# A change to a kernel

A Trainium2 kernel in raw Bass. Each change is traced through the code before it is run; then its result is given, and at the end why.

## The inputs

From the reference program:

~~~python
kernel_name = 'mk_conv_preact_d2_conv_nchw64_25e247'
~~~

The reference program's inputs, by name, type and shape:

~~~text
x: float32 [16, 64, 112, 112]
L0_conv_conv_w: float32 [4, 64, 64, 3, 3]
L0_conv_att_w1: float32 [16, 64]
L0_conv_att_w2: float32 [4, 16]
L1_conv_w1: float32 [2, 4, 16, 16]
L1_conv_w2: float32 [2, 4, 16, 16]
L1_conv_b1: float32 [2, 4, 16]
L1_conv_b2: float32 [2, 4, 16]
~~~

## The kernel

This version passes the check below. Parts that the changes do not touch are left out, as marked.

~~~python
import concourse.bass as bass
from concourse import mybir
from contextlib import ExitStack
import numpy as np
B, C, H, W = 16, 64, 112, 112
NEXP = 4
HID = 16
HW = H * W
PC = 32
UNITS = C // PC
TURN = 4
HALF = H // 2
GROUP_N = 2 * HW
WP = W + 2
ROWS = 8
NCONV = H // ROWS
TAPS = 9 * C
NS1 = PC // 2
JG = 2
NG = W // (4 * JG)
NB = 3
ZW = NB * H
RW = NB * HALF
EG = 4
NE = PC // EG
CH = 8
NCH = HALF // CH
CK = CH * W
RG = 4
NR = PC // 2 // RG
RB = NB * 64
TLC = 8
NTL = PC // TLC
LW = 128
SPILL = LW - W
S5 = 5.0
EPS = 1e-5
def _constants():
# ... lines 39 to 45 left out
    def matrix(f):
        n, p = H, (len(f) - 1) // 2
        m = np.zeros((n, n))
        for o in range(n):
            for t, v in enumerate(f):
                k = o + t - p
                k = -1 - k if k < 0 else (2 * n - 1 - k if k >= n else k)
                m[k, o] += v
        return m
    H0, H1, G0, G1 = (matrix(f) for f in (h0, h1, g0, g1))
    P = H0 @ G0
    def split(m):
        hi = m.astype(np.float16)
        return hi, (m - hi.astype(np.float64)).astype(np.float16)
# ... lines 60 to 91 left out
    c["m1s"] = np.concatenate([np.repeat(np.tile(m1[hp].reshape(2, 4), (PC, 1)), PC, 1) for hp in (0, 1)], 1)
    c["m1s"] = np.tile(c["m1s"], (2, 1)).astype(np.float32)
# ... lines 94 to 106 left out
    c["gsel"] = np.tile(gs, (1, UNITS))
    c["half"] = np.full((128, 1), -0.5, np.float32)
    return c, dict(mix=float(h0.sum() * h1.sum()), hh=float(h1.sum() ** 2), low=float((h0.sum() * g0.sum()) ** 2))
CONSTS, SUMS = _constants()
def dynconv_dtcwt_kernel(nc, A, out):
    fp32, fp16 = mybir.dt.float32, mybir.dt.float16
    ALU, ACT, AX = mybir.AluOpType, mybir.ActivationFunctionType, mybir.AxisListType
    ctx = ExitStack()
    with ctx:
        def sb(name, shape, dt):
            return ctx.enter_context(nc.sbuf_tensor(name, shape, dt))
# ... lines 118 to 124 left out
        m2w = sb("m2w", [128, UNITS, 2, 128], fp16)
# ... lines 126 to 134 left out
        T = sb("T", [H, 2, 2, W // 2, PC, 2], fp16)
# ... lines 136 to 138 left out
        TL = TLw[:, :, 0:PC * W].rearrange("p a (c w) -> p a c w", w=W)
        Y2w = sb("Y2", [128, 4 * PC * W + SPILL], fp16)
        Y2 = Y2w[:, 0:4 * PC * W].rearrange("p (a b c w) -> p a b c w", a=2, b=2, c=PC)
        x0 = Y2w[:].bitcast(fp32)[:, 0:HALF * W]
        Y1w = sb("Y1", [128, 2 * PC * W + SPILL], fp16)
        Y1 = Y1w[:, 0:2 * PC * W].rearrange("p (a c w) -> p a c w", a=2, c=PC)
        squares = Y1w[0:W, :].bitcast(fp32)
        sq = squares[:, 0:2 * ROWS * C].rearrange("p (s n) -> p s n", s=2)
        acc = squares[:, 2 * ROWS * C:3 * ROWS * C]
        ZN, RN = 2 * JG * ZW, 2 * JG * NB * HALF
        zr = sb("zr", [128, ZN + RN], fp32)
        Z = zr[:, 0:ZN].bitcast(fp16).rearrange("p (s d j n) -> p s d j n", s=2, d=2, j=JG)
        rt = zr[:, ZN:ZN + RN].rearrange("p (j b i) -> p j b i", j=2 * JG, b=NB)
        cw = zr[:, 0:(NEXP - 1) * TAPS]
        R = sb("R", [128, 2, 2, 2 * JG, RB], fp16)
        lt = sb("lt", [H, RG, H], fp32)
        RP = sb("RP", [H, 2, PC // 2, H], fp16)
        Iw = sb("I", [W, 2, 4 * EG * H + SPILL], fp16)
        bias_parts = Iw[0:64, 0, 0:4 * EG * H].rearrange("p (g h) -> p g h", h=H)
        I = Iw[:, :, 0:4 * EG * H].rearrange("p s (a c l h) -> p s a c l h", a=2, c=EG, l=2)
        O = sb("O", [H, 2, EG, W], fp32)
        wc = sb("wc", [128, TAPS], fp32)
# ... lines 161 to 178 left out
        LOG, MX, NMX, SUM, RSUM, EXPD, AW = (sm[:, 10:14], sm[:, 14:15], sm[:, 15:16], sm[:, 16:17], sm[:, 17:18],
                                             sm[:, 20:24], sm[:, 24:28])
        TM = sm[:, 9:10]
        PS = ctx.enter_context(nc.psum_tensor("PS", [128, 8, 512], fp32))
        names = """weights_in stats_in consts_in bst_done pads setup_chain bias_image bias_hi bias_rest bias_lo bias_rows chunk_norm chunk_hi chunk_lo
            a_chain groups pow0 att1 logits expd
            conv_done x1_lo sq_done acc_done x1_last x1_sum sums_done group_sums m0_diag g_chain pow1 scale_row
            shift_sums s1_done t_hi t_lo s2_done z_hi z_lo m1_done r_full r_hi r_lo m2_full m2_done y2_hi y_hi y_lo
            rp_full rp_hi rp_lo tl_done i1_done i_hi i_lo f_done o_ready""".split()
        S = {n: ctx.enter_context(nc.semaphore(n)) for n in names}
        xc_in = [ctx.enter_context(nc.semaphore(f"xc_in{s}")) for s in range(2)]
        xs_in = [ctx.enter_context(nc.semaphore(f"xs_in{s}")) for s in range(2)]
        cw_in = ctx.enter_context(nc.semaphore("cw_in"))
        x0_in = [ctx.enter_context(nc.semaphore(f"x0_in{q}")) for q in range(NCH)]
        o_out = [ctx.enter_context(nc.semaphore(f"o_out{s}")) for s in range(2)]
        block = ctx.enter_context(nc.Block())
        def bands(slot, part):
            return R[:, slot, part, :, :].rearrange("p j (b n) -> p j b n", b=NB)[:, :, :, 0:HALF]
        xin = A["x"].rearrange("b c (f n) -> b f c n", f=2)
        outv = out.rearrange("b c h w -> b h c w")
        A_MOMENTS, A_VARIANCE, A_POOLED, A_HIDDEN, A_LOGITS, A_LINKS = 2, 6, 8, 9, 12, 22
        G_SUMS, G_POW, G_SCALES, G_BIAS, G_ROWS, G_LINKS, N_SETUP = 1, 5, 9, 11, 13, 15, 6
        S1_BANKS, I_BANKS, F_BANKS = (2, 3, 4, 6), (0, 2), (4, 5)
        NEXT_BANKS = (7, 6)
        Y_BANKS, Y_FIRST = ((4, 7), (5, 6)), 3
        Z_BANKS, Z_SECOND = 0, 6
        SPLIT = NE // 2
        RP_STEPS, TL_FIRST = (4, 7, 10, 12), 3
        XS_CHUNKS = (NCH - NCH // 2, NCH // 2)
        def y_banks(g):
            return Y_BANKS[g % 2 if g >= Y_FIRST else 0]
        def next_steps(e):
            return range(2 * e + 1 + (e > 3), 2 * e + 3 + (e >= 3))
        def pairs(first, last, body, unroll=2, skip=0):
            for t in range(skip, (last - first) // unroll):
                for o in range(unroll):
                    body(t * unroll + (first + o), o, t)
        def straight(first, last, body, unroll=2):
            for i in range(first, last):
                body(i, (i - first) % unroll, (i - first) // unroll)
        @block.sync
        def _(sp):
            def load_chunk(n, q):
                for f in range(2):
                    c0 = (q % NCH) * CK
                    sp.dma_start(xc[64 * f:64 * f + 64, q % 2, :],
                                 xin[bass.ds(n, 1), f, :, c0:c0 + CK].rearrange("a c n -> (a c) n"))\
                      .then_inc(xc_in[q % 2], 16)
            def first_loads_of(n, nn):
                for q in range(2):
                    sp.wait_ge(S["chunk_lo"], nn * NCH - 1 + q)
                    sp.nop(nofuse=True)
                    load_chunk(n, q)
            def measure_loads(n, nn):
                for q in range(2, NCH + 2):
                    sp.wait_ge(S["bst_done"], nn * 2 * NCH + 2 * (q - 1))
                    sp.nop(nofuse=True)
                    load_chunk(n, q)
            def stack_rows(q):
                for part in range(2):
                    for f in range(2):
                        r0 = 1 + f * HALF + q * CH
                        sp.dma_start(xs[64 * part:64 * part + 64, r0:r0 + CH, :],
                                     xring[64 * f:64 * f + 64, q % 2, part, :, :]).then_inc(xs_in[q % 2], 16)
            def stack_pairs(q):
                for odd in range(2):
                    for f in range(2):
                        m0 = (f * HALF + q * CH) // 2 + 1 - odd
                        sp.dma_start(xp[64 * odd:64 * odd + 64, m0:m0 + CH // 2, :],
                                     xring[64 * f:64 * f + 64, q % 2, 0, 1 - odd:CH:2, :]).then_inc(xs_in[q % 2], 16)
            def load_experts():
                sp.dma_start(cw, A["cw"][:, 0:(NEXP - 1) * TAPS]).then_inc(cw_in, 16)
            def store_and_split(n, u, p, after, later, nn):
                if p == 1:
                    sp.wait_ge(S["m1_done"], (u + 1) * NG)
                    sp.wait_ge(S["r_lo"], (u + 1) * NG)
                    load_experts()
                def store(e):
                    sp.wait_ge(S["o_ready"], u * NE + e + 1)
                    sp.dma_start(outv[bass.ds(n, 1), :, e * EG + p * PC:(e + 1) * EG + p * PC, :].rearrange("a h c w -> (a h) c w"),
                                 O[:, e % 2, :, :]).then_inc(o_out[e % 2], 16)
                store(0)
                for e in range(1, NE):
                    store(e)
                    if p == 1 and e == NE - 2:
                        first_loads_of(later, nn + 1)
                    q = p * SPLIT + (e - 1) // 2
                    if q >= NCH:
                        continue
                    if e % 2:
                        sp.wait_ge(S["chunk_lo"], nn * NCH + q + 1)
                        if q + 2 < NCH:
                            load_chunk(after, NCH + q + 2)
                        stack_rows(q)
                    if e % 2 == 0 or e == NE - 1:
                        stack_pairs(q)
            for s in range(2):
                sp.sem_inc(o_out[s], 16)
            sp.dma_start(xc[:, 0, 0:512], A["m1raw"]).then_inc(S["weights_in"], 16)
            sp.dma_start(rt[:, :, :, :].rearrange("p a b c -> p (a b c)")[:, 0:256], A["m2raw"]).then_inc(S["weights_in"], 16)
            for name in first_loads:
                sp.dma_start(k[name][:], A[name]).then_inc(S["weights_in"], 16)
            for q in range(NCH):
                for f in range(2):
                    sp.dma_start(x0[64 * f:64 * f + 64, q * CK:(q + 1) * CK], xin[0, f, :, q * CK:(q + 1) * CK])\
                      .then_inc(x0_in[q], 16)
            for name in stat_loads:
                sp.dma_start(k[name][:], A[name]).then_inc(S["stats_in"], 16)
            for name in late_loads:
# ... lines 288 to 313 left out
        def _(pe):
            mm = nc.tensor.matmul
            HI_LO = ((0, 0), (0, 1), (1, 0))
            def x1_channel(part, ch):
                return x1w[0:W, bass.ds((part * C + ch) * H, LW)]
            def group_moments(nn):
                pe.wait_ge(S["a_chain"], nn * A_LINKS + A_MOMENTS)
                mm(PS[:, 5, 0:2], k["selg"][:], sm[:, 0:2], start=True, stop=True)
                mm(PS[:, 5, 2:3], k["selc"][:], sm[:, 0:1], start=True, stop=True).then_inc(S["groups"], 1)
            def attention_hidden(nn):
                pe.wait_ge(S["a_chain"], nn * A_LINKS + A_POOLED)
                pe.nop(nofuse=True)
                mm(PS[0:HID, 5, 4:5], k["aw1"][:], POOL[0:C, :], start=True, stop=True).then_inc(S["att1"], 1)
            def attention_logits(nn):
                pe.wait_ge(S["a_chain"], nn * A_LINKS + A_HIDDEN)
                mm(PS[:, 5, 8:8 + NEXP], hb, k["aw2"][:], start=True, stop=True).then_inc(S["logits"], 1)
# ... lines 330 to 358 left out
            def row_step(u, g, used=None, banks=Z_BANKS, lo_wait=None):
# ... lines 360 to 362 left out
                for part in range(2):
                    if part and lo_wait is not None:
                        pe.wait_ge(S["t_lo"], lo_wait)
                    for jp in range(JG):
# ... lines 367 to 376 left out
            def mix1(u, p, g, slot, reuse):
                pe.wait_ge(S["z_hi"], u * NG + g + 1)
                if reuse:
                    pe.wait_ge(S["r_full"], u * NG + g)
                for n, (dpart, wpart, hp) in enumerate((d, w, q) for d, w in HI_LO for q in range(2)):
                    if n == 4:
                        pe.wait_ge(S["z_lo"], u * NG + g + 1)
                    for jj in range(2):
                        r = slice(64 * jj, 64 * jj + 64)
                        mv = Z[r, slot, dpart, :, :].rearrange("p j (b q i) -> p j b q i", b=NB, q=2)[:, :, :, hp, :]
                        i = mm(PS[:, 2 + jj, 0:JG * RW], m1w[r, p, hp, wpart, :], mv, start=(n == 0), stop=(n == 5))
                i.then_inc(S["m1_done"], 1)
            def mix2(u, p, g, slot):
                banks = y_banks(g)
                pe.wait_ge(S["r_hi"], u * NG + g + 1)
                if g != 0 and g != Y_FIRST:
                    used = g - 1 if g < Y_FIRST else g - 2
                    pe.wait_ge(S["y_hi"], u * NG + used + 1)
                    pe.wait_ge(S["y_lo"], u * NG + used + 1)
                def halves(dpart, wpart):
                    for jj in range(2 * JG):
                        o1 = PS[:, banks[1], 0:256].rearrange("p (c w) -> p c w", w=4 * JG)[:, :, 2 * jj:2 * jj + 2]
                        for hp in range(2):
                            i = mm(o1[64 * hp:64 * hp + 64], R[:, slot, dpart, jj, 0:64], m2w[:, p, wpart, 64 * hp:64 * hp + 64],
                                   start=(jj == 0 and dpart + wpart == 0), stop=(jj == 2 * JG - 1 and dpart == 1),
                                   skip_group_check=True)
                    return i
                def full(dpart, wpart):
                    for jj in range(2 * JG):
                        o2 = PS[:, banks[0], :].rearrange("p (q w) -> p q w", w=4 * JG)[:, :, 2 * jj:2 * jj + 2]
                        i = mm(o2, R[:, slot, dpart, jj, 64:192], m2w[:, p, wpart, :],
                               start=(jj == 0 and dpart + wpart == 0), stop=(jj == 2 * JG - 1 and dpart == 1),
                               skip_group_check=True)
                    return i
                full(0, 0)
                full(0, 1)
                pe.wait_ge(S["r_lo"], u * NG + g + 1)
                i = full(1, 0)
                i.then_inc(S["m2_full"], 1)
# ... lines 416 to 419 left out
            def rows_low(u, e):
                if e >= 2:
                    pe.wait_ge(S["i_hi"], u * NE + e - 1)
                    pe.wait_ge(S["i_lo"], u * NE + e - 1)
                if e % (NE // NR) == 0:
                    pe.wait_ge(S["rp_hi"], u * NR + e // (NE // NR) + 1)
                    pe.wait_ge(S["rp_lo"], u * NR + e // (NE // NR) + 1)
                for c in range(EG):
                    a, ch = 224 * (c % 2), e * EG + c
                    for n, (dpart, f) in enumerate(HI_LO):
                        mm(PS[:, I_BANKS[e % 2] + c // 2, a:a + 112], TLw[:, dpart, bass.ds(ch * W, LW)], RP[:, f, ch // 2, :],
                           start=(c % 2 == 0 and n == 0), stop=False, skip_group_check=True)
# ... lines 432 to 444 left out
            def cols_residual(u, p, e):
                if e >= 2:
                    pe.wait_ge(S["o_ready"], u * NE + e - 1)
                bank = F_BANKS[e % 2]
                for c in range(EG):
                    ch = p * PC + e * EG + c
                    mm(PS[:, bank, 112 * c:112 * c + 112], x1w[:, bass.ds(ch * H, LW)], k["irest"][:], start=(c == 0), stop=False,
                       skip_group_check=True)
                    mm(PS[:, bank, 112 * c:112 * c + 112], x1_channel(1, ch), k["irest"][0:W, :], start=False, stop=False,
                       skip_group_check=True)
            def cols_bands(u, e):
                pe.wait_ge(S["i_hi"], u * NE + e + 1)
                pe.wait_ge(S["i_lo"], u * NE + e + 1)
                for c in range(EG):
                    for dpart, band, f in ((0, 0, 0), (0, 0, 112), (1, 0, 0), (0, 1, 224), (1, 1, 224)):
                        n0 = ((dpart * EG + c) * 2 + band) * H
                        i = mm(PS[:, F_BANKS[e % 2], 112 * c:112 * c + 112], Iw[:, e % 2, n0:n0 + LW],
                               k["icol"][:, f:f + 112], start=False,
                               stop=(band == 1 and dpart == 1 and c == EG - 1), skip_group_check=True)
                i.then_inc(S["f_done"], 1)
            def shift_sums(nn):
                pe.wait_ge(S["g_chain"], nn * G_LINKS + G_SCALES)
                for p in range(UNITS):
                    for n, (dpart, wpart, hp) in enumerate((d, w, q) for d, w in HI_LO for q in range(2)):
                        i = mm(PS[:, 5, 2 * C + p:2 * C + p + 1], m1w[0:64, p, hp, wpart, :], shift16[0:64, dpart, p:p + 1],
                               start=(n == 0), stop=(n == 5), skip_group_check=True)
                i.then_inc(S["shift_sums"], 1)
            def mixing(u, p, sums, early, between, small_read):
                if p == 0:
                    sums()
                    pe.wait_ge(S["t_hi"], (u + 1) * NS1)
                    row_step(u, 0, lo_wait=(u + 1) * NS1)
                row_step(u, 1, banks=Z_SECOND)
                mix1(u, p, 0, 0, False)
                row_step(u, 2, 1)
                mix1(u, p, 1, 1, True)
                early()
                for g in range(3, NG):
                    row_step(u, g, g)
                    if g - 3 == Y_FIRST:
                        small_read()
                    mix2(u, p, g - 3, (g - 3) % 2)
                    if g - 3 == 1:
                        between()
                    mix1(u, p, g - 1, (g - 1) % 2, True)
                mix2(u, p, NG - 3, (NG - 3) % 2)
                mix1(u, p, NG - 1, (NG - 1) % 2, True)
                pe.wait_ge(S["tl_done"], (u + 1) * NTL)
                pe.wait_ge(S["z_lo"], (u + 1) * NG)
                rows_low(u, 0)
                mix2(u, p, NG - 2, 0)
                mix2(u, p, NG - 1, 1)
                pe.wait_ge(S["r_full"], (u + 1) * NG)
                rows_low(u, 1)
                pe.wait_ge(S["y_hi"], u * NG + NG - 1)
                pe.wait_ge(S["y_lo"], u * NG + NG - 1)
                pe.wait_ge(S["bias_rows"], 16 * 4 * EG)
                cols_residual(u, p, 0)
                if p == 0:
                    column_step(u + 1, 1, 0, NEXT_BANKS[0], 0)
# ... lines 505 to 535 left out
            def chunk_in(n, q):
                pe.wait_ge(xs_in[q % 2], n * (128 * XS_CHUNKS[q % 2]) + 128 * (q // 2 + 1))
            def first_bank(n):
                pe.wait_ge(S["a_chain"], (n + 1) * A_LINKS)
                chunk_in(n, 0)
                chunk_in(n, 1)
                conv_bank(0, 0)
# ... lines 543 to 557 left out
                def conv(kk, o, t):
                    pe.wait_ge(S["x1_sum"], b * NCONV + kk - 1)
                    conv_bank(kk, o)
# ... lines 561 to 586 left out
                def scale_row():
                    pe.wait_ge(S["g_chain"], b * G_LINKS + G_ROWS)
                    mm(PS[:, 5, C:2 * C], ones32[0:C, :], gd[:, :, :].rearrange("p a g -> p (a g)"), start=True,
                       stop=True).then_inc(S["scale_row"], 1)
                def next_moments():
                    pe.wait_ge(S["g_chain"], (b + 1) * G_LINKS)
                    group_moments(b + 1)
# ... lines 594 to 606 left out
        def _(act):
            copy = nc.scalar.copy
            def conv(b, kk, slot, reuse, last=False):
                act.wait_ge(S["conv_done"], b * NCONV + kk + 1)
                hi = copy(x1[:, 0, :, bass.ds(kk * ROWS, ROWS)], PS[0:W, 6 + slot, :].rearrange("p (r c) -> p c r", r=ROWS))
                if last:
                    hi.then_inc(S["x1_last"], 1)
                    act.wait_ge(S["x1_lo"], (b + 1) * NCONV)
                if reuse:
                    act.wait_ge(S["acc_done"], b * NCONV + kk - 1)
                nc.scalar.activation(sq[:, slot, :], PS[0:W, 6 + slot, :], ACT.Square).then_inc(S["sq_done"], 1)
            def t_hi(u, s, bank):
                act.wait_ge(S["s1_done"], u * NS1 + s + 1)
                copy(T[:, 0, :, :, bass.ds(s * 2, 2), :].rearrange("p l v c q -> p (l v) (c q)"),
                     PS[0:H, bank, 0:448].rearrange("p (n m) -> p n m", m=4)).then_inc(S["t_hi"], 1)
            def z_hi(u, p, g, slot, reuse=True, banks=Z_BANKS):
                act.wait_ge(S["s2_done"], u * NG + g + 1)
                if reuse:
                    act.wait_ge(S["m1_done"], u * NG + g - 1)
                nc.scalar.activation(Z[:, slot, 0, :, :], PS[:, banks:banks + JG, 0:ZW], ACT.Copy,
                                     scale=scol[:, p:p + 1]).then_inc(S["z_hi"], 1)
            def r_full(u, p, g, reuse=True):
                act.wait_ge(S["m1_done"], u * NG + g + 1)
                if reuse:
                    act.wait_ge(S["r_lo"], u * NG + g)
                for i, c0, c1 in ((0, 0, 2 * HALF), (1, 2 * HALF, NB * HALF)):
                    ins = nc.scalar.activation(rt[:, :, :, :].rearrange("p (j q) b i -> p q j (b i)", j=JG)[:, :, :, c0:c1],
                                               PS[:, 2:4, 0:JG * RW].rearrange("p q (j n) -> p q j n", j=JG)[:, :, :, c0:c1],
                                               ACT.Relu, bias=b1s[:, i, p:p + 1])
                ins.then_inc(S["r_full"], 1)
            def y_hi(u, g, banks):
                act.wait_ge(S["m2_full"], u * NG + g + 1)
                w = bass.ds(g * (4 * JG), 4 * JG)
                copy(Y2[:, 0, :, :, w], PS[:, banks[0], :].rearrange("p (q c w) -> p q c w", q=2, w=4 * JG))\
                    .then_inc(S["y2_hi"], 1)
                act.wait_ge(S["m2_done"], u * NG + g + 1)
                copy(Y1[:, 0, :, w], PS[:, banks[1], 0:256].rearrange("p (c w) -> p c w", w=4 * JG))\
                    .then_inc(S["y_hi"], 1)
            def rp_hi(u, r):
                act.wait_ge(S["rp_full"], u * NR + r + 1)
                copy(RP[:, 0, bass.ds(r * RG, RG), :].rearrange("p g h -> p (g h)"), lt[:].rearrange("p g h -> p (g h)"))\
                    .then_inc(S["rp_hi"], 1)
            def i_hi(u, e):
                act.wait_ge(S["i1_done"], u * NE + e + 1)
                if e >= 2:
                    act.wait_ge(S["f_done"], u * NE + e - 1)
                copy(I[:, e % 2, 0, :, :, :].rearrange("p (a c) l h -> p a (c l h)", a=2),
                     PS[0:W, I_BANKS[e % 2]:I_BANKS[e % 2] + 2, 0:448])\
                    .then_inc(S["i_hi"], 1)
            def ring_hi(nn, q, slot, source, stacked):
                act.wait_ge(S["chunk_norm"], nn * NCH + q + 1)
                if stacked is not None:
                    act.wait_ge(xs_in[slot], (nn * XS_CHUNKS[slot] + stacked) * 128)
                copy(xring[:, slot, 0, :, 1:1 + W], source.rearrange("p (r w) -> p r w", r=CH))\
                    .then_inc(S["chunk_hi"], 1)
            def mixing(u, p, biased):
                z_hi(u, p, 0, 0, False)
                z_hi(u, p, 1, 1, False, Z_SECOND)
                if p == 0:
                    biased()
                r_full(u, p, 0, False)
                for g in range(2, NG):
                    z_hi(u, p, g, g % 2)
                    if g >= 3:
                        y_hi(u, g - 3, y_banks(g - 3))
                    r_full(u, p, g - 1)
                    if g - 1 in RP_STEPS:
                        rp_hi(u, RP_STEPS.index(g - 1))
                y_hi(u, NG - 3, y_banks(NG - 3))
                r_full(u, p, NG - 1)
                y_hi(u, NG - 2, y_banks(NG - 2))
                y_hi(u, NG - 1, y_banks(NG - 1))
                if p == 0:
                    t_hi(u + 1, 0, NEXT_BANKS[0])
            def inverse(u, p, nn, small):
                i_hi(u, 0)
                for e in range(NE - 1):
                    if p == 0:
                        for s in next_steps(e)[:2]:
                            t_hi(u + 1, s, NEXT_BANKS[s % 2])
                    i_hi(u, e + 1)
                    if p == 0:
                        for s in next_steps(e)[2:]:
                            t_hi(u + 1, s, NEXT_BANKS[s % 2])
                    q = p * SPLIT + e // 2
                    if e % 2 == 0 and q < NCH:
                        ring_hi(nn, q, q % 2, xc[:, (q + 1) % 2, :], q // 2 if q >= 2 else None)
                    if e == 0:
                        small()
            def expo(nn):
                act.wait_ge(S["a_chain"], nn * A_LINKS + A_LOGITS)
                nc.scalar.activation(EXPD, LOG, ACT.Exp, bias=NMX, accum_out=SUM).then_inc(S["expd"], 1)
            act.wait_ge(S["bias_image"], 1)
            copy(bias_parts, bias).then_inc(S["bias_hi"], 1)
            act.wait_ge(S["bias_rest"], 1)
            copy(bias_parts[32:64], bias[32:64]).then_inc(S["bias_lo"], 1)
            act.wait_ge(S["pads"], 1)
            for q in range(NCH):
                ring_hi(0, q, q % 2, x0[:, q * CK:(q + 1) * CK], q // 2 if q >= 2 else None)
                if q == 1:
                    expo(0)
            act.wait_ge(S["consts_in"], 16 * len(late_loads))
            conv(0, 0, 0, False)
            with act.Fori(0, B) as b:
                conv(b, 1, 1, False)
                pairs(2, NCONV - 2, lambda kk, o, t: conv(b, kk, o, True))
# ... lines 713 to 715 left out
                for s in range(NS1):
                    t_hi(u0, s, S1_BANKS[s % 4])
                act.wait_ge(S["g_chain"], b * G_LINKS + G_SCALES)
                mixing(u0, 0, lambda: act.wait_ge(S["g_chain"], b * G_LINKS + G_BIAS))
                inverse(u0, 0, b + 1, lambda: None)
                mixing(u1, 1, None)
# ... lines 722 to 724 left out
        def _(dve):
            v = nc.vector
            def tt(o, a, b_, op):
                return v.tensor_tensor(o, a, b_, op)
            def chain(name, per, nn):
                state = [0]
                def link(build):
                    if state[0]:
                        dve.wait_ge(S[name], nn * per + state[0])
                    state[0] += 1
                    build().then_inc(S[name], 1)
                def last():
                    assert state[0] == per
                    dve.wait_ge(S[name], (nn + 1) * per)
                    dve.nop(nofuse=True)
                link.last, link.state = last, state
                return link
            def measure(nn, g, slot, half, count):
                if half == 0:
                    dve.wait_ge(xc_in[slot], ((nn - 1) * NCH + count) * 32)
                v.bn_stats(bst[:, bass.ds(g, 1), :].rearrange("p a n -> p (a n)"),
                           xc[:, slot, half * (CK // 2):(half + 1) * (CK // 2)]).then_inc(S["bst_done"], 1)
            def normalise(nn, slot, count):
                dve.wait_ge(xc_in[slot], ((nn - 1) * NCH + count) * 32)
                v.tensor_scalar(xc[:, slot, :], xc[:, slot, :], GM, RS, ALU.subtract, ALU.mult)\
                    .then_inc(S["chunk_norm"], 1)
            def moments(nn, link):
                dve.wait_ge(S["bst_done"], (nn + 1) * 2 * NCH)
                dve.nop(nofuse=True)
                link(lambda: v.bn_aggr(sm[:, 0:2], bst[:, :, :].rearrange("p a n -> p (a n)")))
                link(lambda: v.scalar_tensor_tensor(EX2, MEAN, MEAN, EX2, ALU.mult, ALU.add))
            def variance(nn, link):
                dve.wait_ge(S["groups"], nn + 1)
                link(lambda: v.tensor_copy(sm[:, 2:5], PS[:, 5, 0:3]))
                link(lambda: v.scalar_tensor_tensor(TM, GM, GM, GE2, ALU.mult, ALU.subtract))
                link(lambda: v.tensor_scalar(TM, TM, -1.0, 0.0, ALU.mult, ALU.max))
                link(lambda: v.tensor_scalar_add(VAR, TM, EPS))
            def pooled(nn, link):
                dve.wait_ge(S["pow0"], nn + 1)
                link(lambda: tt(SD, VAR, RS, ALU.mult))
                link(lambda: v.tensor_scalar(POOL, CM, GM, RS, ALU.subtract, ALU.mult))
            def hidden(nn, link):
                dve.wait_ge(S["att1"], nn + 1)
                link(lambda: v.tensor_scalar(hb, PS[0:HID, 5, 4:5].to_broadcast([HID, 128]), 0.0, None, ALU.max))
            def logits(nn, link):
                dve.wait_ge(S["logits"], nn + 1)
                link(lambda: v.tensor_copy(LOG, PS[:, 5, 8:8 + NEXP]))
                link(lambda: v.reduce_max(MX, LOG, AX.X))
                link(lambda: v.tensor_scalar_mul(NMX, MX, -1.0))
# ... lines 774 to 779 left out
                def expert(e):
                    if e == NEXP - 1:
                        link(lambda: v.tensor_scalar(wc[:], cw_last[:], AW[:, e:e + 1], None, ALU.mult))
                    else:
                        link(lambda: v.scalar_tensor_tensor(wc[:], cw[:, e * TAPS:(e + 1) * TAPS], AW[:, e:e + 1], wc[:],
                                                            ALU.mult, ALU.add))
# ... lines 786 to 797 left out
            def gn1_steps(b, link):
                MU, SQ, VR, RSTD, SHIFT = (gcol[:, i, :] for i in range(5))
# ... lines 800 to 824 left out
            def gn1_bias(b, link):
                dve.wait_ge(S["shift_sums"], b + 1)
                for i, band in enumerate(("mix", "hh")):
                    link(lambda: v.scalar_tensor_tensor(b1s[:, i, :], PS[:, 5, 2 * C:2 * C + UNITS], -SUMS[band], k["b1"][:],
                                                        ALU.mult, ALU.add))
                assert link.state[0] == G_BIAS
            def gn1_columns(link):
                sel = k["gsel"][:].rearrange("p (u g) -> p u g", u=UNITS)
                for i in range(2):
                    link(lambda: tt(gd[:, i, :].rearrange("p (u g) -> p u g", u=UNITS), sel,
                                    gcol[0:C, 3 + i, :].unsqueeze(2).to_broadcast([C, UNITS, PC // 2]), ALU.mult))
                assert link.state[0] == G_ROWS
            def gn1_rows(b, link):
                dve.wait_ge(S["scale_row"], b + 1)
                link(lambda: v.tensor_copy(gst[:, :, :].rearrange("p a g -> p (a g)"), PS[:, 5, C:2 * C]))
                link(lambda: v.scalar_tensor_tensor(crow[:].rearrange("p (g c) -> p g c", c=2),
                                                    gst[:, 1, :].unsqueeze(2).to_broadcast([128, C // 2, 2]), -SUMS["low"],
                                                    PS[:, 5, 0:C].rearrange("p (g c) -> p g c", c=2), ALU.mult, ALU.add))
            def conv(b, kk, slot, last=False):
                if last:
                    dve.wait_ge(S["x1_last"], b + 1)
                else:
                    dve.wait_ge(S["sq_done"], b * NCONV + kk + 1)
                r = bass.ds(kk * ROWS, ROWS)
                tt(x1[:, 1, :, r], PS[0:W, 6 + slot, :].rearrange("p (r c) -> p c r", r=ROWS), x1[:, 0, :, r],
                   ALU.subtract).then_inc(S["x1_lo"], 1)
                if last:
                    dve.wait_ge(S["sq_done"], (b + 1) * NCONV)
                v.tensor_reduce(bank_sum[:, slot, :], PS[0:W, 6 + slot, :].rearrange("p (r c) -> p c r", r=ROWS), AX.X, ALU.add)\
                    .then_inc(S["x1_sum"], 1)
            def t_lo(u, s, bank):
                dve.wait_ge(S["t_hi"], u * NS1 + s + 1)
                hi, lo = (T[:, i, :, :, bass.ds(s * 2, 2), :].rearrange("p l v c q -> p (l v) (c q)") for i in range(2))
                tt(lo, PS[0:H, bank, 0:448].rearrange("p (n m) -> p n m", m=4), hi, ALU.subtract)\
                    .then_inc(S["t_lo"], 1)
            def z_lo(u, p, g, slot, banks=Z_BANKS):
                dve.wait_ge(S["z_hi"], u * NG + g + 1)
                v.scalar_tensor_tensor(Z[:, slot, 1, :, :], PS[:, banks:banks + JG, 0:ZW], scol[:, p:p + 1],
                                       Z[:, slot, 0, :, :], ALU.mult, ALU.subtract).then_inc(S["z_lo"], 1)
            def r_hi(u, g, slot, reuse=True):
                dve.wait_ge(S["r_full"], u * NG + g + 1)
                if reuse:
                    dve.wait_ge(S["m2_done"], u * NG + g - 1)
                v.tensor_copy(bands(slot, 0), rt[:, :, :, :]).then_inc(S["r_hi"], 1)
            def y_lo(u, g, banks):
                dve.wait_ge(S["y2_hi"], u * NG + g + 1)
                w = bass.ds(g * (4 * JG), 4 * JG)
                hi, lo = (Y2[:, i, :, :, w] for i in range(2))
                tt(lo, PS[:, banks[0], :].rearrange("p (q c w) -> p q c w", q=2, w=4 * JG), hi, ALU.subtract)
                dve.wait_ge(S["y_hi"], u * NG + g + 1)
                hi, lo = (Y1[:, i, :, w] for i in range(2))
                tt(lo, PS[:, banks[1], 0:256].rearrange("p (c w) -> p c w", w=4 * JG), hi, ALU.subtract)\
                    .then_inc(S["y_lo"], 1)
            def rp_full(u, p, r, reuse=True):
                if reuse:
                    dve.wait_ge(S["rp_lo"], u * NR + r)
                g0 = r * RG + p * (PC // 2)
                tt(lt[:], k["lowf"][:].unsqueeze(1).to_broadcast([H, RG, H]),
                   gst[0:H, 0, bass.ds(g0, RG)].unsqueeze(2).to_broadcast([H, RG, H]), ALU.mult)\
                    .then_inc(S["rp_full"], 1)
            def i_lo(u, e):
                dve.wait_ge(S["i_hi"], u * NE + e + 1)
                hi, lo = (I[:, e % 2, i, :, :, :].rearrange("p (a c) l h -> p a (c l h)", a=2) for i in range(2))
                tt(lo, PS[0:W, I_BANKS[e % 2]:I_BANKS[e % 2] + 2, 0:448], hi, ALU.subtract).then_inc(S["i_lo"], 1)
            def output(u, p, e):
                dve.wait_ge(S["f_done"], u * NE + e + 1)
                dve.wait_ge(o_out[e % 2], (u * (NE // 2) + (e // 2 + 1)) * 16)
                c0 = p * PC + e * EG
                v.scalar_tensor_tensor(O[:, e % 2, :, :],
                                       PS[0:H, F_BANKS[e % 2], 0:EG * W].rearrange("p (c w) -> p c w", c=EG),
                                       1.0 / (S5 * S5), crow[0:H, c0:c0 + EG].unsqueeze(2).to_broadcast([H, EG, W]),
                                       ALU.mult, ALU.add).then_inc(S["o_ready"], 1)
            def mixing(u, p, scales, between):
                scales[0]()
                if p == 0:
                    z_lo(u, p, 0, 0)
                z_lo(u, p, 1, 1, Z_SECOND)
                r_hi(u, 0, 0, False)
                for g in range(2, NG):
                    z_lo(u, p, g, g % 2)
                    if g >= 3:
                        y_lo(u, g - 3, y_banks(g - 3))
                    r_hi(u, g - 1, (g - 1) % 2, g > 2)
                    if g == 2:
                        scales[1]()
                    if g == 4:
                        between()
                    if g in RP_STEPS:
                        rp_full(u, p, RP_STEPS.index(g), g > RP_STEPS[0])
                y_lo(u, NG - 3, y_banks(NG - 3))
                r_hi(u, NG - 1, 1)
                dve.wait_ge(S["r_hi"], (u + 1) * NG)
                tt(bands(1, 1), rt[:, :, :, :], bands(1, 0), ALU.subtract).then_inc(S["r_lo"], 1)
                y_lo(u, NG - 2, y_banks(NG - 2))
                y_lo(u, NG - 1, y_banks(NG - 1))
                if p == 0:
                    t_lo(u + 1, 0, NEXT_BANKS[0])
            def inverse(u, p, nn, small):
                small(-1)
                i_lo(u, 0)
                for e in range(NE - 1):
                    q = p * SPLIT + e // 2
                    if e % 2 == 0 and q < NCH:
                        normalise(nn, (q + 1) % 2, 4 + (q + 1) // 2)
                    if p == 0:
                        for s in next_steps(e)[:2]:
                            t_lo(u + 1, s, NEXT_BANKS[s % 2])
                    i_lo(u, e + 1)
                    if p == 0:
                        for s in next_steps(e)[2:]:
                            t_lo(u + 1, s, NEXT_BANKS[s % 2])
                    output(u, p, e)
                    small(e)
                if p == 0:
# ... lines 939 to 941 left out
            v.memset(x1w[96:128, C * H:C * H + SPILL], 0.0)
            v.memset(ones32[:], 1.0)
            n_setup = [0]
            def slink(ins):
                n_setup[0] += 1
                ins.then_inc(S["setup_chain"], 1)
                dve.wait_ge(S["setup_chain"], n_setup[0])
            dve.wait_ge(S["weights_in"], 16 * (len(first_loads) + 2))
            raw = xc[:, 0, 0:512].rearrange("p (u n) -> p u n", u=UNITS)
            raw2 = rt[:, :, :, :].rearrange("p a b c -> p (a b c)")[:, 0:256].rearrange("p (u n) -> p u n", u=UNITS)
            tt(bias, k["b2u"][:].unsqueeze(1).to_broadcast([64, C // EG, H]),
               k["b2"][:].unsqueeze(2).to_broadcast([64, C // EG, H]), ALU.mult).then_inc(S["bias_image"], 1)
            for r, signs, w in ((raw, "m1s", [m1w[:, :, :, i, :].rearrange("p u q n -> p (u q) n") for i in range(2)]),
                                (raw2, "m2s", [m2w[:, :, i, :] for i in range(2)])):
                n = k[signs].shape[1]
                slink(tt(r, r, k[signs][:].unsqueeze(1).to_broadcast([128, UNITS, n]), ALU.mult))
                r = r.rearrange("p u (q n) -> p (u q) n", n=128)
                slink(v.tensor_copy(w[0], r))
                slink(tt(w[1], r, w[0], ALU.subtract))
            assert n_setup[0] == N_SETUP
            def setup_attention(link):
                moments(0, link)
                dve.wait_ge(S["bias_hi"], 1)
                tt(bias[32:64], bias[32:64], bias_parts[32:64], ALU.subtract).then_inc(S["bias_rest"], 1)
                variance(0, link)
                pooled(0, link)
                for q in range(NCH):
                    part = x0[:, q * CK:(q + 1) * CK]
                    v.tensor_scalar(part, part, GM, RS, ALU.subtract, ALU.mult).then_inc(S["chunk_norm"], 1)
                hidden(0, link)
                logits(0, link)
# ... lines 973 to 986 left out
                def bank(kk, o, t):
                    if kk:
                        conv(b, kk, o % 2)
                    measure(nn, kk, o // 2, o % 2, t + 1)
# ... lines 991 to 1003 left out
                def rows():
                    gn1_rows(b, glink)
                    glink.last()
                dve.wait_ge(S["g_chain"], b * G_LINKS + G_SCALES)
                def columns():
                    gn1_bias(b, glink)
                    gn1_columns(glink)
                    moments(nn, link)
                mixing(u0, 0, (columns, rows), lambda: variance(nn, link))
                def small0(e):
                    if e == -1:
                        pooled(nn, link)
# ... lines 1016 to 1018 left out
                def small1(e):
                    if e == -1:
                        logits(nn, link)
                    else:
                        if e == 0:
                            steps[0] = kernel_steps(nn, link)
                        next(steps[0], None)
# ... lines 1026 to 1031 left out
        def _(pool):
# ... lines 1033 to 1043 left out
                    pool.wait_ge(S["acc_done"], b * NCONV + kk)
                    v.tensor_tensor(acc, acc, sq[:, slot, :], ALU.add)
                    pool.wait_ge(S["x1_sum"], b * NCONV + kk + 1)
                    v.tensor_tensor(acc_sum[:], acc_sum[:], bank_sum[:, slot, :], ALU.add).then_inc(S["acc_done"], 1)
            def power(done, ready, count, o, a, e):
                pool.wait_ge(S[ready], count)
                v.tensor_tensor(o, a, e, ALU.pow).then_inc(S[done], 1)
            def r_lo(u, g, slot):
                pool.wait_ge(S["r_hi"], u * NG + g + 1)
                v.tensor_tensor(bands(slot, 1), rt[:, :, :, :], bands(slot, 0), ALU.subtract).then_inc(S["r_lo"], 1)
            def ring_lo(nn, q, slot, source):
                pool.wait_ge(S["chunk_hi"], nn * NCH + q + 1)
                v.tensor_tensor(xring[:, slot, 1, :, 1:1 + W], source.rearrange("p (r w) -> p r w", r=CH),
                                xring[:, slot, 0, :, 1:1 + W], ALU.subtract).then_inc(S["chunk_lo"], 1)
            def rp_lo(u, r):
                pool.wait_ge(S["rp_hi"], u * NR + r + 1)
                o = bass.ds(r * RG, RG)
                v.tensor_tensor(RP[:, 1, o, :].rearrange("p g h -> p (g h)"), lt[:].rearrange("p g h -> p (g h)"),
                                RP[:, 0, o, :].rearrange("p g h -> p (g h)"), ALU.subtract).then_inc(S["rp_lo"], 1)
            def low_part(u, n, part):
                pool.wait_ge(S["t_lo"], u * NS1 + (n + 1) * (TLC // 2))
                pool.nop(nofuse=True)
                cs = slice(n * TLC, n * TLC + TLC)
                ins = v.tensor_copy(TL[:, part, cs, :].rearrange("p c (v q) -> p c v q", q=2),
                                    T[:, part, 0, :, cs, :].rearrange("p v c q -> p c v q"))
                if part:
                    ins.then_inc(S["tl_done"], 1)
            def low_copy(u, n):
                low_part(u, n, 0)
                low_part(u, n, 1)
            def ring_chunk(nn, q):
                ring_lo(nn, q, q % 2, xc[:, (q + 1) % 2, :])
            def next_low(u, nn):
                for n in range(NTL):
                    ring_chunk(nn, n)
                    pool.wait_ge(S["i1_done"], u * NE + (n + 1) * (TLC // EG))
                    low_copy(u + 1, n)
            def mixing(u, p, after):
                r_lo(u, 0, 0)
                for g in range(2, NG):
                    r_lo(u, g - 1, (g - 1) % 2)
                    if g - 1 in RP_STEPS:
                        rp_lo(u, RP_STEPS.index(g - 1))
                    if p == 0 and TL_FIRST <= g < TL_FIRST + 2 * NTL:
                        low_part(u, (g - TL_FIRST) // 2, (g - TL_FIRST) % 2)
                    if g == 5:
                        after()
            v.memset(xs[:, 0, :], 0.0)
            v.memset(xsw[:, (H + 1) * WP:], 0.0)
            v.memset(xp[:, 0, :], 0.0)
            v.memset(xpw[:, (H // 2) * WP:], 0.0)
# ... lines 1095 to 1100 left out
            for col in (0, W + 1):
                for slot in range(2):
                    ins = v.memset(xring[:, slot, :, :, col].rearrange("p a r -> p (a r)"), 0.0)
            ins.then_inc(S["pads"], 1)
            v.memset(R[:, 0, :, :, :].rearrange("p b c d -> p (b c d)"), 0.0)
            v.memset(R[:, 1, :, :, :].rearrange("p b c d -> p (b c d)"), 0.0).then_inc(S["pads"], 1)
# ... lines 1107 to 1120 left out
def _layout(a):
# ... lines 1122 to 1140 left out
    d["b1"] = np.stack([np.tile(b1.reshape(2, C)[:, u * PC:(u + 1) * PC].reshape(-1), 2) for u in range(UNITS)], 1)
# ... lines 1142 to 1144 left out
def kernel(**inputs):
    import concourse.bacc as _bacc
    from concourse.bass_utils import run_bass_kernel_spmd as _run
    nc = _bacc.Bacc("TRN2", target_bir_lowering=False, num_devices=1, dynamic_dma_scratch_size=2048)
    arrays = _layout({n: np.asarray(v) for n, v in inputs.items()})
    aps = {n: nc.dram_tensor(f"in_{n}", a.shape, mybir.dt.from_np(a.dtype), kind="ExternalInput").ap()
           for n, a in arrays.items()}
    out = nc.dram_tensor("out", (B, C, H, W), mybir.dt.float32, kind="ExternalOutput").ap()
    dynconv_dtcwt_kernel(nc, aps, out)
    r = _run(nc, [{f"in_{n}": a for n, a in arrays.items()}], core_ids=[0])
    return r.results[0]["out"]
~~~

## The check

Each version is built for the chip and then run in the instruction-level simulator with its race detector on. The run must end, and the outputs must be finite and agree with the reference within bounds. A version can fail by a data race, a semaphore race, a deadlock, NaN or inf, wrong values, a read of memory that it has not written, or a refusal by the build. The simulator fills memory that was never written with NaN and refuses most reads of bytes that still belong to an earlier tile. The race detector takes semaphore waits and drains, with what follows from them, as order. Queue order serves between TensorE's matmuls and transposes, except in the row-tile case below; on another engine it does not order a compute instruction's write after an earlier compute instruction's read, whatever the distance. It also counts as data races, when nothing orders them, two engines on one PSUM bank and 32-partition quadrant, reads included; two matmuls from different row tiles of one tiling mode into one bank and quadrant; and two Pool instructions in which different Q7 cores both read or both write the same 16 partitions, the cores being counted from each operand's start partition. A wait on an engine's compute instruction covers its earlier compute instructions. Most reads of SBUF or PSUM bytes last written under another tensor's name are refused, padding included.

## Change 1, to the kernel above

~~~diff
--- before.py
+++ after.py
@@ -146,9 +146,10 @@
         sq = squares[:, 0:2 * ROWS * C].rearrange("p (s n) -> p s n", s=2)
         acc = squares[:, 2 * ROWS * C:3 * ROWS * C]
         ZN, RN = 2 * JG * ZW, 2 * JG * NB * HALF
-        zr = sb("zr", [128, ZN + RN], fp32)
+        zr = sb("zr", [128, ZN + 2 * RN], fp32)
         Z = zr[:, 0:ZN].bitcast(fp16).rearrange("p (s d j n) -> p s d j n", s=2, d=2, j=JG)
-        rt = zr[:, ZN:ZN + RN].rearrange("p (j b i) -> p j b i", j=2 * JG, b=NB)
+        rt = zr[:, ZN:ZN + 2 * RN].rearrange("p (s j b i) -> p s j b i", s=2, j=2 * JG, b=NB)
+        raw2 = zr[:, ZN:ZN + 256]
         cw = zr[:, 0:(NEXP - 1) * TAPS]
         R = sb("R", [128, 2, 2, 2 * JG, RB], fp16)
         lt = sb("lt", [H, RG, H], fp32)
@@ -203,7 +204,8 @@
         Y_BANKS, Y_FIRST = ((4, 7), (5, 6)), 3
         Z_BANKS, Z_SECOND = 0, 6
         SPLIT = NE // 2
-        RP_STEPS, TL_FIRST = (4, 7, 10, 12), 3
+        RP_STEPS, TL_FIRST = (9, 11), 3
+        RP_LATER = {0: (0, 2), 1: (0, 3), 2: (1, 0), 3: (1, 1), 4: (1, 2), 6: (1, 3)}
         XS_CHUNKS = (NCH - NCH // 2, NCH // 2)
         def y_banks(g):
             return Y_BANKS[g % 2 if g >= Y_FIRST else 0]
@@ -275,7 +277,7 @@
             for s in range(2):
                 sp.sem_inc(o_out[s], 16)
             sp.dma_start(xc[:, 0, 0:512], A["m1raw"]).then_inc(S["weights_in"], 16)
-            sp.dma_start(rt[:, :, :, :].rearrange("p a b c -> p (a b c)")[:, 0:256], A["m2raw"]).then_inc(S["weights_in"], 16)
+            sp.dma_start(raw2, A["m2raw"]).then_inc(S["weights_in"], 16)
             for name in first_loads:
                 sp.dma_start(k[name][:], A[name]).then_inc(S["weights_in"], 16)
             for q in range(NCH):
@@ -628,9 +630,9 @@
             def r_full(u, p, g, reuse=True):
                 act.wait_ge(S["m1_done"], u * NG + g + 1)
                 if reuse:
-                    act.wait_ge(S["r_lo"], u * NG + g)
+                    act.wait_ge(S["r_lo"], u * NG + g - 1)
                 for i, c0, c1 in ((0, 0, 2 * HALF), (1, 2 * HALF, NB * HALF)):
-                    ins = nc.scalar.activation(rt[:, :, :, :].rearrange("p (j q) b i -> p q j (b i)", j=JG)[:, :, :, c0:c1],
+                    ins = nc.scalar.activation(rt[:, g % 2, :, :, :].rearrange("p (j q) b i -> p q j (b i)", j=JG)[:, :, :, c0:c1],
                                                PS[:, 2:4, 0:JG * RW].rearrange("p q (j n) -> p q j n", j=JG)[:, :, :, c0:c1],
                                                ACT.Relu, bias=b1s[:, i, p:p + 1])
                 ins.then_inc(S["r_full"], 1)
@@ -670,7 +672,7 @@
                     if g >= 3:
                         y_hi(u, g - 3, y_banks(g - 3))
                     r_full(u, p, g - 1)
-                    if g - 1 in RP_STEPS:
+                    if p == 0 and g - 1 in RP_STEPS:
                         rp_hi(u, RP_STEPS.index(g - 1))
                 y_hi(u, NG - 3, y_banks(NG - 3))
                 r_full(u, p, NG - 1)
@@ -691,6 +693,9 @@
                     q = p * SPLIT + e // 2
                     if e % 2 == 0 and q < NCH:
                         ring_hi(nn, q, q % 2, xc[:, (q + 1) % 2, :], q // 2 if q >= 2 else None)
+                    if p == 0 and e in RP_LATER:
+                        later, r = RP_LATER[e]
+                        rp_hi(u + later, r)
                     if e == 0:
                         small()
             def expo(nn):
@@ -865,7 +870,7 @@
                 dve.wait_ge(S["r_full"], u * NG + g + 1)
                 if reuse:
                     dve.wait_ge(S["m2_done"], u * NG + g - 1)
-                v.tensor_copy(bands(slot, 0), rt[:, :, :, :]).then_inc(S["r_hi"], 1)
+                v.tensor_copy(bands(slot, 0), rt[:, slot, :, :, :]).then_inc(S["r_hi"], 1)
             def y_lo(u, g, banks):
                 dve.wait_ge(S["y2_hi"], u * NG + g + 1)
                 w = bass.ds(g * (4 * JG), 4 * JG)
@@ -909,12 +914,13 @@
                         scales[1]()
                     if g == 4:
                         between()
-                    if g in RP_STEPS:
+                    if p == 0 and g in RP_STEPS:
                         rp_full(u, p, RP_STEPS.index(g), g > RP_STEPS[0])
                 y_lo(u, NG - 3, y_banks(NG - 3))
                 r_hi(u, NG - 1, 1)
                 dve.wait_ge(S["r_hi"], (u + 1) * NG)
-                tt(bands(1, 1), rt[:, :, :, :], bands(1, 0), ALU.subtract).then_inc(S["r_lo"], 1)
+                dve.wait_ge(S["r_lo"], (u + 1) * NG - 1)
+                tt(bands(1, 1), rt[:, 1, :, :, :], bands(1, 0), ALU.subtract).then_inc(S["r_lo"], 1)
                 y_lo(u, NG - 2, y_banks(NG - 2))
                 y_lo(u, NG - 1, y_banks(NG - 1))
                 if p == 0:
@@ -926,6 +932,9 @@
                     q = p * SPLIT + e // 2
                     if e % 2 == 0 and q < NCH:
                         normalise(nn, (q + 1) % 2, 4 + (q + 1) // 2)
+                    if p == 0 and e in RP_LATER:
+                        later, r = RP_LATER[e]
+                        rp_full(u + later, later, r)
                     if p == 0:
                         for s in next_steps(e)[:2]:
                             t_lo(u + 1, s, NEXT_BANKS[s % 2])
@@ -948,11 +957,10 @@
                 dve.wait_ge(S["setup_chain"], n_setup[0])
             dve.wait_ge(S["weights_in"], 16 * (len(first_loads) + 2))
             raw = xc[:, 0, 0:512].rearrange("p (u n) -> p u n", u=UNITS)
-            raw2 = rt[:, :, :, :].rearrange("p a b c -> p (a b c)")[:, 0:256].rearrange("p (u n) -> p u n", u=UNITS)
             tt(bias, k["b2u"][:].unsqueeze(1).to_broadcast([64, C // EG, H]),
                k["b2"][:].unsqueeze(2).to_broadcast([64, C // EG, H]), ALU.mult).then_inc(S["bias_image"], 1)
             for r, signs, w in ((raw, "m1s", [m1w[:, :, :, i, :].rearrange("p u q n -> p (u q) n") for i in range(2)]),
-                                (raw2, "m2s", [m2w[:, :, i, :] for i in range(2)])):
+                                (raw2.rearrange("p (u n) -> p u n", u=UNITS), "m2s", [m2w[:, :, i, :] for i in range(2)])):
                 n = k[signs].shape[1]
                 slink(tt(r, r, k[signs][:].unsqueeze(1).to_broadcast([128, UNITS, n]), ALU.mult))
                 r = r.rearrange("p u (q n) -> p (u q) n", n=128)
@@ -1050,7 +1058,7 @@
                 v.tensor_tensor(o, a, e, ALU.pow).then_inc(S[done], 1)
             def r_lo(u, g, slot):
                 pool.wait_ge(S["r_hi"], u * NG + g + 1)
-                v.tensor_tensor(bands(slot, 1), rt[:, :, :, :], bands(slot, 0), ALU.subtract).then_inc(S["r_lo"], 1)
+                v.tensor_tensor(bands(slot, 1), rt[:, slot, :, :, :], bands(slot, 0), ALU.subtract).then_inc(S["r_lo"], 1)
             def ring_lo(nn, q, slot, source):
                 pool.wait_ge(S["chunk_hi"], nn * NCH + q + 1)
                 v.tensor_tensor(xring[:, slot, 1, :, 1:1 + W], source.rearrange("p (r w) -> p r w", r=CH),
@@ -1076,13 +1084,19 @@
             def next_low(u, nn):
                 for n in range(NTL):
                     ring_chunk(nn, n)
+                    if 2 * n in RP_LATER:
+                        later, r = RP_LATER[2 * n]
+                        rp_lo(u + later, r)
                     pool.wait_ge(S["i1_done"], u * NE + (n + 1) * (TLC // EG))
                     low_copy(u + 1, n)
+                    if 2 * n + 1 in RP_LATER:
+                        later, r = RP_LATER[2 * n + 1]
+                        rp_lo(u + later, r)
             def mixing(u, p, after):
                 r_lo(u, 0, 0)
                 for g in range(2, NG):
                     r_lo(u, g - 1, (g - 1) % 2)
-                    if g - 1 in RP_STEPS:
+                    if p == 0 and g - 1 in RP_STEPS:
                         rp_lo(u, RP_STEPS.index(g - 1))
                     if p == 0 and TL_FIRST <= g < TL_FIRST + 2 * NTL:
                         low_part(u, (g - TL_FIRST) // 2, (g - TL_FIRST) % 2)
~~~

### Trace

1. The diff in order.
- `zr` grows by RN fp32. `rt` gains a slot axis `s`, and `raw2` becomes a view at `zr[:, ZN:ZN+256]`.
- `RP_STEPS` becomes (9, 11), and `RP_LATER` maps inverse steps 0,1,2,3,4,6 to (unit offset, r).
- The m2raw DMA targets `raw2`.
- `r_full` writes `rt[:, g % 2]` and waits on `r_lo` one lower.
- ACT `rp_hi`, DVE `rp_full` and Pool `rp_lo` run in mixing only for p == 0. The rest run in the p == 0 inverse.
- `r_hi`, `r_lo` and the DVE tail `tt` read a slot of `rt`. The tail gains a wait on `r_lo`.
- `raw2`'s local definition goes, and its use is rearranged.

2. Constants: NG=14, NE=8, NR=4, NTL=4, NS1=16, SPLIT=4, HALF=56, ZN=1344, RN=672. `zr` grows by 2688 bytes per partition. Some allocations are left out, so no total can be formed. `rt` is 2·4·3·56=1344 elements, which matches 2·RN.

3. `raw2`: is it the same memory as before, and written before it is read? The old view was the first 256 elements of `rt`, also at offset ZN. The DMA increments `weights_in`, and DVE waits for `16 * (len(first_loads) + 2)`. With the local assignment removed, the closure name resolves. The rearranged view is [128, 2, 128], as before. `cw` takes elements 0 to 26, inside Z and below `rt`. Nothing changes in content.

4. Slot agreement. `r_full(g)` writes g%2. `r_hi(u, 0, 0)`, `r_hi(u, g - 1, (g - 1) % 2)` and `r_hi(u, 13, 1)` all read that slot. Pool's r_lo for 0..12 uses the same parity, and the tail reads slot 1 for g=13. The two activations cover columns 0..111 and 112..167 of 168, so each slot is fully written. Indexing the slot leaves a 4-D pattern like the former one.

5. Can `r_full(g)` overwrite a slot still being read? The previous user is g-2. The wait is `u * NG + g - 1`, met once `r_lo(g-2)` has finished. `r_lo(g-2)` itself waited for `r_hi(g-2)`, so both readers are covered: g=2 waits for count 1, g=7 for 6, g=13 for 12. For g=0 and 1, the previous unit's readers are r_lo 12 and 13. ACT's `y_hi(u-1, 13)` waits for `m2_full`, and that mix2 waits for r_lo (u)·14, which needs every increment. ACT therefore holds the order before `r_full(u, 0)`.

6. `r_lo` is incremented by Pool 13 times and by DVE once per unit. Formerly r_full(13) waited for 13 Pool increments, ordering the DVE one. That wait is now 12, so could DVE's increment pass Pool's thirteenth? The added `dve.wait_ge(S["r_lo"], (u + 1) * NG - 1)` demands 13 first. Next unit, Pool's first increment waits for `r_hi(u+1, 0)`, issued by DVE after the tail. No wait can be met by two different increments.
Pool reaches r_lo(12) after r_hi(12), which DVE issued earlier, so the new wait cannot cycle.

7. R slots: `r_hi(g)` waits for m2_done g-1, so mix2(g-2) is complete, and that mix2 waited for r_lo(g-2). Pool's write of part 1 follows r_hi(g). PSUM banks 2 and 3 remain guarded by mix1's `r_full` wait. The looser ACT pace does not touch them.

8. Order of RP production. DVE, ACT and Pool must agree on the sequence.
- DVE: u0 r0 at g=9 and r1 at g=11; inverse e=0 r2, e=1 r3; then u1 r0, r1, r2, r3 at e=2, 3, 4, 6.
- ACT: after r_full(9) and r_full(11), then the same e list.
- Pool: after r_lo(9) and r_lo(11), then in `next_low` n=0: keys 0, 1; n=1: 2, 3; n=2: 4; n=3: 6.
The three sequences match, four per unit. The call of `next_low` is in left-out lines. Its ring chunks 0..3 and `low_copy(u + 1, n)` fit p == 0, as before.

9. Is `lt` overwritten too early? `rp_full(u+later, later, r)` has reuse True and waits for rp_lo ≥ (u+later)·4+r; for u1 r0 that is all four of u0. r0 of u0 has no wait; its predecessor is u1 r3 of the last batch. rows_low(u1, 6) waited for that rp_lo, then i1_done, i_hi and DVE's i_lo follow, before the next mixing. `rp_lo` waits for rp_hi, so ACT's read is covered too.

10. Is RP overwritten while u0 still reads it? rows_low(e) reads pairs 2e and 2e+1, so r serves e=2r and 2r+1. On ACT, `i_hi(u, e + 1)` precedes `rp_hi` and waits for i1_done u·8+e+2.
- e=2 writes r0; rows 0..3 are done, and 0, 1 are needed.
- e=3 writes r1; 0..4 done, 2, 3 needed.
- e=4 writes r2; 0..5 done, 4, 5 needed.
- e=6 writes r3; 0..7 done, 6, 7 needed.
Pool's low half waits for rp_hi. Each overwrite lands after its last reader, e=4 having no slack. rows_high is left out, but i_hi evacuates the banks after the whole of step e.

11. Values: `g0 = r * RG + p * (PC // 2)` with p=`later` picks 16..31 for u1. `gst` was written at g=2 of the u0 mixing by `gn1_rows`, with `glink.last()` waiting, in the same batch.

12. Deadlock: the mixing steps first. rp_full(r1) at DVE g=11 needs rp_lo(r0), done by Pool after r_lo(9), which needs r_hi(9) from DVE g=10. That is earlier.
In the inverse, DVE e=1 waits for rp_lo(u, 2), which Pool does in n=0 before `low_copy`. DVE e=2 waits for rp_lo(u, 3), which Pool does after low_copy(0), needing t_lo s=0..3; s=3 is DVE e=1. DVE e=3 needs rp_lo(u1, 0), placed before low_copy(1). e=4 needs rp_lo(u1, 1), after low_copy(1), which needs s=7 from e=3. e=6 needs rp_lo(u1, 2), before low_copy(2). All are met.

13. PE: rows_low(u, 4) needs r2, made at e=0 and not dependent on later rows. rows_low(u, 6) needs r3, hence t_lo s=3. rows_low(u, 4) already waits for i_hi(2) and i_lo(2), which ACT and DVE issue after t_hi and t_lo of s=3, so column_step 3 must already precede it. SP's stacks need chunk_lo(1), which Pool reaches after rp_lo(u, 3); ring_hi(2) at e=4 needs only the stacks of q=0. No cycle appears.

14. Weighing: no fault was found. The riskiest new access is u1's RP refill during u0's inverse, closed by `act.wait_ge(S["i1_done"], u * NE + e + 1)` inside the preceding i_hi; next is the two-engine `r_lo`, closed by the added DVE wait. What remains open is SBUF space for 2688 bytes, which cannot be totalled. The forecast is a pass.

Verdict before the run: it passes the check (chance of passing: 85 in 100).

### Result

The version passed the check. It also gave the right result on a Trainium2 chip.

## Why change 1 passed

A near version failed with a semaphore race:

~~~text
SemaphoreRace: DVE (I-19364) increments semaphore 142:r_lo from 13 to 14 and is not ordered after PE (I-2420)'s wait for it >= 13, which can be met by Pool (I-20121) (incremented it to 13) and also by this update: on hardware the wait may pass after either.
~~~

From that version to this one:

~~~diff
--- before.py
+++ after.py
@@ -920,4 +920,5 @@
                 r_hi(u, NG - 1, 1)
                 dve.wait_ge(S["r_hi"], (u + 1) * NG)
+                dve.wait_ge(S["r_lo"], (u + 1) * NG - 1)
                 tt(bands(1, 1), rt[:, 1, :, :, :], bands(1, 0), ALU.subtract).then_inc(S["r_lo"], 1)
                 y_lo(u, NG - 2, y_banks(NG - 2))
~~~

Giving `rt` two slots let `r_full` wait one lower: `act.wait_ge(S["r_lo"], u * NG + g - 1)`. With `NG` = 14, Pool increments `r_lo` for g = 0 to 12 and DVE's tail `tt` makes the fourteenth. In the kernel before the change `r_full(13)` waited for 13, so DVE, which waits for `r_full`, could only increment after Pool's thirteenth. Now `r_full(13)` waits for 12, and that chain no longer separates the two engines.

The line that restores the order is `dve.wait_ge(S["r_lo"], (u + 1) * NG - 1)`. The near version differs only by lacking it. The message shows the effect: DVE (I-19364) takes `r_lo` from 13 to 14, and PE (I-2420)'s wait for 13 can be met by Pool (I-20121) or by DVE. The count fits `mix2` for g = 12 in the first unit. Had DVE come first, that wait could pass while Pool still writes `bands(0, 1)`; this is likely, not run on a chip.

The rule, from the message, is that a counted wait must not be satisfiable by either of two unordered increments. The other risk, refilling `RP` and `lt` during the inverse, is held by the `i1_done` and `rp_lo` waits.

The trace in hindsight. Step 6 decided the case: it found that the lowered wait had carried the Pool-to-DVE order and that the added wait replaces it, which the near version's message confirms.

Step 3 is false: "`cw` takes elements 0 to 26, inside Z and below `rt`". `TAPS` is 9·64 = 576, so `cw` is 3·576 = 1728 elements, 0 to 1727; `rt` slot 0 starts at 1344, an overlap of 384. `load_experts` waits for all of the unit's `m1_done` and `r_lo`, which covers the earlier readers. Later `cw` reads lie in `kernel_steps`, partly left out.

The space total left open in steps 2 and 14 is settled by the build. Steps 8, 10 and 13 leaned on the left-out `next_low` call, `rows_high` and `column_step`.

To carry over. When double buffering lets a wait drop by one, check whether that wait also ordered two engines that increment the same semaphore, and look for a wait that keeps the last engine's increment behind the other's.
